# Synchronisation of the down-projection banks between VectorE and ScalarE in the final mixture layer

A Trainium2 kernel in raw Bass, reviewed for correctness before it was run.

## The reference

~~~python
import numpy as np
import jax
import jax.numpy as jnp
def _softmax(x, axis=-1):
    return jax.nn.softmax(x, axis=axis)
def _gelu(x):
    return jax.nn.gelu(x, approximate=True)
def _silu(x):
    return jax.nn.silu(x)
def _sigmoid(x):
    return jax.nn.sigmoid(x)
def _layernorm(x, axis=-1, eps=1e-05):
    m = jnp.mean(x, axis=axis, keepdims=True)
    v = jnp.var(x, axis=axis, keepdims=True)
    return (x - m) / jnp.sqrt(v + eps)
def _scatter_add(tgt, idx, src, axis=0):
    return tgt.at[idx].add(src)
def _segment_sum(src, seg, n):
    return jax.ops.segment_sum(src, seg, n)
kernel_name = 'mk_seq_preln_d2_jaxref_r8_be0096'
def setup_inputs(seed: int=0):
    np.random.seed(seed)
    _w = jnp.asarray
    def _L0_attn_setup():
        import jax, jax.numpy as jnp
        import numpy as np
        HIDDEN_DIM = 128
        NUM_HEADS = 16
        LN_EPS = 1e-06
        def _layernorm(x, scale, bias):
            mu = jnp.mean(x, axis=-1, keepdims=True)
            var = jnp.mean(jnp.square(x - mu), axis=-1, keepdims=True)
            return (x - mu) * jax.lax.rsqrt(var + LN_EPS) * scale + bias
        key = jax.random.key(seed)
        ks = jax.random.split(key, 4)
        B, S, D = (2, 256, HIDDEN_DIM)
        x = jax.random.normal(ks[0], (B, S, D), dtype=jnp.float32)
        scale = 1.0 / np.sqrt(D)
        wq = jax.random.normal(ks[1], (D, HIDDEN_DIM), dtype=jnp.float32) * scale
        wk = jax.random.normal(ks[2], (D, HIDDEN_DIM), dtype=jnp.float32) * scale
        wv = jax.random.normal(ks[3], (D, HIDDEN_DIM), dtype=jnp.float32) * scale
        ln_scale = jnp.ones((D,), dtype=jnp.float32)
        ln_bias = jnp.zeros((D,), dtype=jnp.float32)
        return {'x': x, 'ln_scale': ln_scale, 'ln_bias': ln_bias, 'wq': wq, 'wk': wk, 'wv': wv}
    _L0_attn_in = _L0_attn_setup()
    def _L0_ffn_setup():
        import jax, jax.numpy as jnp
        import numpy as np
        B, S, D, E, H, K = (4, 256, 128, 8, 64, 2)
        key = jax.random.key(seed)
        ks = jax.random.split(key, 11)
        sc = 0.02
        return {'x': jax.random.normal(ks[0], (B, S, D), dtype=jnp.float32), 'gate_W': jax.random.normal(ks[1], (D, E), dtype=jnp.float32) * sc, 'W1': jax.random.normal(ks[2], (E, D, H), dtype=jnp.float32) * sc, 'b1': jnp.zeros((E, H), dtype=jnp.float32), 'W2': jax.random.normal(ks[3], (E, H, D), dtype=jnp.float32) * sc, 'b2': jnp.zeros((E, D), dtype=jnp.float32), 'Ws1': jax.random.normal(ks[4], (D, H), dtype=jnp.float32) * sc, 'bs1': jnp.zeros((H,), dtype=jnp.float32), 'Ws2': jax.random.normal(ks[5], (H, D), dtype=jnp.float32) * sc, 'bs2': jnp.zeros((D,), dtype=jnp.float32), 'route_scale': jnp.ones((), dtype=jnp.float32)}
    _L0_ffn_in = _L0_ffn_setup()
    def _L1_attn_setup():
        import jax, jax.numpy as jnp
        import numpy as np
        B, T, HID = (16, 64, 128)
        NH, NKV, D = (8, 4, 128)
        THETA = 10000.0
        def _rotate_half(x):
            x1, x2 = (x[..., :x.shape[-1] // 2], x[..., x.shape[-1] // 2:])
            return jnp.concatenate((-x2, x1), axis=-1)
        key = jax.random.key(seed)
        k0, k1, k2, k3, k4 = jax.random.split(key, 5)
        s = 0.02
        return {'hidden_states': jax.random.normal(k0, (B, T, HID), dtype=jnp.float32), 'Wq': s * jax.random.normal(k1, (HID, NH * D), dtype=jnp.float32), 'Wk': s * jax.random.normal(k2, (HID, NKV * D), dtype=jnp.float32), 'Wv': s * jax.random.normal(k3, (HID, NKV * D), dtype=jnp.float32), 'Wo': s * jax.random.normal(k4, (NH * D, HID), dtype=jnp.float32)}
    _L1_attn_in = _L1_attn_setup()
    def _L1_ffn_setup():
        import jax, jax.numpy as jnp
        import numpy as np
        ALPHA = 1.702
        LIMIT = 7.0
        EPS = 1e-05
        E = 16
        K = 4
        def _swiglu(h):
            x_glu = jnp.minimum(h[..., ::2], LIMIT)
            x_lin = jnp.clip(h[..., 1::2], LIMIT, LIMIT)
            return x_glu * jax.nn.sigmoid(ALPHA * x_glu) * (x_lin + 1.0)
        key = jax.random.key(seed)
        ks = jax.random.split(key, 7)
        B, T, H, I = (1, 256, 128, 128)
        x = jax.random.normal(ks[0], (B, T, H), jnp.float32)
        scale = jnp.ones((H,), jnp.float32)
        gate_w = jax.random.normal(ks[1], (E, H), jnp.float32) * 0.02
        gate_b = jnp.zeros((E,), jnp.float32)
        mlp1_w = jax.random.normal(ks[2], (E, 2 * I, H), jnp.float32) * 0.02
        mlp1_b = jax.random.normal(ks[3], (E, 2 * I), jnp.float32) * 0.02
        mlp2_w = jax.random.normal(ks[4], (E, H, I), jnp.float32) * 0.02
        mlp2_b = jax.random.normal(ks[5], (E, H), jnp.float32) * 0.02
        return dict(x=x, scale=scale, gate_w=gate_w, gate_b=gate_b, mlp1_w=mlp1_w, mlp1_b=mlp1_b, mlp2_w=mlp2_w, mlp2_b=mlp2_b)
    _L1_ffn_in = _L1_ffn_setup()
    _d = {'L0_attn_x': _L0_attn_in['x'], 'L0_attn_ln_scale': _L0_attn_in['ln_scale'], 'L0_attn_ln_bias': _L0_attn_in['ln_bias'], 'L0_attn_wq': _L0_attn_in['wq'], 'L0_attn_wk': _L0_attn_in['wk'], 'L0_attn_wv': _L0_attn_in['wv'], 'L0_ffn_gate_W': _L0_ffn_in['gate_W'], 'L0_ffn_W1': _L0_ffn_in['W1'], 'L0_ffn_b1': _L0_ffn_in['b1'], 'L0_ffn_W2': _L0_ffn_in['W2'], 'L0_ffn_b2': _L0_ffn_in['b2'], 'L0_ffn_Ws1': _L0_ffn_in['Ws1'], 'L0_ffn_bs1': _L0_ffn_in['bs1'], 'L0_ffn_Ws2': _L0_ffn_in['Ws2'], 'L0_ffn_bs2': _L0_ffn_in['bs2'], 'L0_ffn_route_scale': _L0_ffn_in['route_scale'], 'L1_attn_Wq': _L1_attn_in['Wq'], 'L1_attn_Wk': _L1_attn_in['Wk'], 'L1_attn_Wv': _L1_attn_in['Wv'], 'L1_attn_Wo': _L1_attn_in['Wo'], 'L1_ffn_scale': _L1_ffn_in['scale'], 'L1_ffn_gate_w': _L1_ffn_in['gate_w'], 'L1_ffn_gate_b': _L1_ffn_in['gate_b'], 'L1_ffn_mlp1_w': _L1_ffn_in['mlp1_w'], 'L1_ffn_mlp1_b': _L1_ffn_in['mlp1_b'], 'L1_ffn_mlp2_w': _L1_ffn_in['mlp2_w'], 'L1_ffn_mlp2_b': _L1_ffn_in['mlp2_b']}
    _x0 = _d['L0_attn_x']
    _d['L0_attn_x'] = jax.random.normal(jax.random.fold_in(jax.random.key(seed), 1), (2, 1024, 128), dtype=_x0.dtype)
    del _x0
    return _d
def reference(L0_attn_x, L0_attn_ln_scale, L0_attn_ln_bias, L0_attn_wq, L0_attn_wk, L0_attn_wv, L0_ffn_gate_W, L0_ffn_W1, L0_ffn_b1, L0_ffn_W2, L0_ffn_b2, L0_ffn_Ws1, L0_ffn_bs1, L0_ffn_Ws2, L0_ffn_bs2, L0_ffn_route_scale, L1_attn_Wq, L1_attn_Wk, L1_attn_Wv, L1_attn_Wo, L1_ffn_scale, L1_ffn_gate_w, L1_ffn_gate_b, L1_ffn_mlp1_w, L1_ffn_mlp1_b, L1_ffn_mlp2_w, L1_ffn_mlp2_b):
    def _L0_attn_ref(x, ln_scale, ln_bias, wq, wk, wv):
        import jax, jax.numpy as jnp
        import numpy as np
        HIDDEN_DIM = 128
        NUM_HEADS = 16
        LN_EPS = 1e-06
        def _layernorm(x, scale, bias):
            mu = jnp.mean(x, axis=-1, keepdims=True)
            var = jnp.mean(jnp.square(x - mu), axis=-1, keepdims=True)
            return (x - mu) * jax.lax.rsqrt(var + LN_EPS) * scale + bias
        bs, sl, fdim = x.shape
        h, hd = (NUM_HEADS, HIDDEN_DIM // NUM_HEADS)
        xn = _layernorm(x, ln_scale, ln_bias)
        q = (xn @ wq).reshape(bs, sl, h, hd).transpose(0, 2, 1, 3)
        k = (xn @ wk).reshape(bs, sl, h, hd).transpose(0, 2, 1, 3)
        v = (xn @ wv).reshape(bs, sl, h, hd).transpose(0, 2, 1, 3)
        scores = jnp.einsum('bhid,bhjd->bhij', q, k)
        probs = jax.nn.softmax(scores / jnp.sqrt(jnp.float32(HIDDEN_DIM)), axis=-1)
        out = jnp.einsum('bhij,bhjd->bhid', probs, v)
        out = out.transpose(0, 2, 1, 3).reshape(bs, sl, -1) + xn
        return out
    def _L0_ffn_ref(x, gate_W, W1, b1, W2, b2, Ws1, bs1, Ws2, bs2, route_scale):
        import jax, jax.numpy as jnp
        import numpy as np
        B, S, D, E, H, K = (4, 256, 128, 8, 64, 2)
        scores = jax.nn.sigmoid(x @ gate_W) * route_scale
        topk_scores, topk_idx = jax.lax.top_k(scores, K)
        topk_w = topk_scores / topk_scores.sum(-1, keepdims=True)
        onehot = jax.nn.one_hot(topk_idx, E, dtype=x.dtype)
        gate_full = jnp.einsum('bsk,bske->bse', topk_w, onehot)
        h = jax.nn.gelu(jnp.einsum('bsd,edh->bseh', x, W1) + b1, approximate=False)
        y = jnp.einsum('bseh,ehd->bsed', h, W2) + b2
        expert_out = jnp.einsum('bse,bsed->bsd', gate_full, y)
        shared = jax.nn.gelu(x @ Ws1 + bs1, approximate=False) @ Ws2 + bs2
        return expert_out + shared
    def _L1_attn_ref(hidden_states, Wq, Wk, Wv, Wo):
        import jax, jax.numpy as jnp
        import numpy as np
        B, T, HID = (16, 64, 128)
        NH, NKV, D = (8, 4, 128)
        THETA = 10000.0
        def _rotate_half(x):
            x1, x2 = (x[..., :x.shape[-1] // 2], x[..., x.shape[-1] // 2:])
            return jnp.concatenate((-x2, x1), axis=-1)
        b, t, _ = hidden_states.shape
        q = (hidden_states @ Wq).reshape(b, t, NH, D).transpose(0, 2, 1, 3)
        k = (hidden_states @ Wk).reshape(b, t, NKV, D).transpose(0, 2, 1, 3)
        v = (hidden_states @ Wv).reshape(b, t, NKV, D).transpose(0, 2, 1, 3)
        inv_freq = 1.0 / THETA ** (jnp.arange(0, D, 2, dtype=jnp.float32) / D)
        freqs = jnp.outer(jnp.arange(t, dtype=jnp.float32), inv_freq)
        emb = jnp.concatenate((freqs, freqs), axis=-1)
        cos, sin = (jnp.cos(emb), jnp.sin(emb))
        q = q * cos + _rotate_half(q) * sin
        k = k * cos + _rotate_half(k) * sin
        groups = NH // NKV
        k = jnp.repeat(k, groups, axis=1)
        v = jnp.repeat(v, groups, axis=1)
        scale = 1.0 / jnp.sqrt(jnp.float32(D))
        attn = jnp.einsum('bhtd,bhsd->bhts', q, k) * scale
        causal = jnp.triu(jnp.ones((t, t), dtype=bool), k=1)
        attn = jnp.where(causal, -jnp.inf, attn)
        attn = jax.nn.softmax(attn, axis=-1)
        out = jnp.einsum('bhts,bhsd->bhtd', attn, v)
        out = out.transpose(0, 2, 1, 3).reshape(b, t, NH * D)
        return out @ Wo
    def _L1_ffn_ref(x, scale, gate_w, gate_b, mlp1_w, mlp1_b, mlp2_w, mlp2_b):
        import jax, jax.numpy as jnp
        import numpy as np
        ALPHA = 1.702
        LIMIT = 7.0
        EPS = 1e-05
        E = 16
        K = 4
        def _swiglu(h):
            x_glu = jnp.minimum(h[..., ::2], LIMIT)
            x_lin = jnp.clip(h[..., 1::2], LIMIT, LIMIT)
            return x_glu * jax.nn.sigmoid(ALPHA * x_glu) * (x_lin + 1.0)
        t = x * jax.lax.rsqrt(jnp.mean(x * x, axis=-1, keepdims=True) + EPS) * scale
        g = jnp.einsum('bth,eh->bte', t, gate_w) + gate_b
        vals, idx = jax.lax.top_k(g, K)
        w = jax.nn.softmax(vals, axis=-1)
        route = jnp.sum(jax.nn.one_hot(idx, E, dtype=t.dtype) * w[..., None], axis=-2)
        route_e = jnp.moveaxis(route, -1, 0)
        def step(acc, p):
            w1, b1, w2, b2, r = p
            h = jnp.einsum('bth,ih->bti', t, w1) + b1
            s = _swiglu(h)
            y = jnp.einsum('bti,hi->bth', s, w2) + b2
            return (acc + r[..., None] * y, None)
        acc, _ = jax.lax.scan(step, jnp.zeros_like(x), (mlp1_w, mlp1_b, mlp2_w, mlp2_b, route_e))
        return x + acc
    x = L0_attn_x
    x = x + _L0_attn_ref(_layernorm(x, axis=-1), L0_attn_ln_scale, L0_attn_ln_bias, L0_attn_wq, L0_attn_wk, L0_attn_wv)
    x = x + _L0_ffn_ref(_layernorm(x, axis=-1), L0_ffn_gate_W, L0_ffn_W1, L0_ffn_b1, L0_ffn_W2, L0_ffn_b2, L0_ffn_Ws1, L0_ffn_bs1, L0_ffn_Ws2, L0_ffn_bs2, L0_ffn_route_scale)
    x = x + _L1_attn_ref(_layernorm(x, axis=-1), L1_attn_Wq, L1_attn_Wk, L1_attn_Wv, L1_attn_Wo)
    x = x + _L1_ffn_ref(_layernorm(x, axis=-1), L1_ffn_scale, L1_ffn_gate_w, L1_ffn_gate_b, L1_ffn_mlp1_w, L1_ffn_mlp1_b, L1_ffn_mlp2_w, L1_ffn_mlp2_b)
    return x
_drawn_inputs = setup_inputs
def setup_inputs(seed=0):
    import zlib
    import numpy as np
    out = dict(_drawn_inputs(seed))
    spreads = {'L0_attn_ln_scale': (1.0, 0.2),
     'L0_attn_ln_bias': (0.0, 0.1),
     'L0_ffn_b1': (0.0, 0.8),
     'L0_ffn_b2': (0.0, 0.1),
     'L0_ffn_bs1': (0.0, 0.8),
     'L0_ffn_bs2': (0.0, 0.1),
     'L1_ffn_scale': (1.0, 0.6),
     'L1_ffn_gate_b': (0.0, 0.361)}
    factors = {'L0_attn_wq': 4.023,
     'L0_attn_wk': 3.959,
     'L0_ffn_W1': 7.964,
     'L0_ffn_W2': 7.369,
     'L0_ffn_Ws1': 5.63,
     'L0_ffn_Ws2': 5.073,
     'L1_attn_Wq': 8.0,
     'L1_attn_Wk': 8.0,
     'L1_attn_Wv': 6.576,
     'L1_attn_Wo': 6.353,
     'L1_ffn_mlp1_b': 24.996,
     'L1_ffn_mlp2_b': 25.868}
    for name, (base, spread) in spreads.items():
        noise = np.random.default_rng([zlib.crc32(name.encode()), seed]).standard_normal(out[name].shape)
        drawn = base * np.exp(spread * noise) if base else spread * noise
        out[name] = jnp.asarray(drawn.astype(out[name].dtype))
    for name, factor in factors.items():
        out[name] = (out[name] * factor).astype(out[name].dtype)
    return out
~~~

## The kernel before

This version failed with a data race:

~~~text
PsumBankConflict: PSUM bank conflict (core 0): DVE READ(m1_down0) and the earlier Activation READ(m1_down0) both use PSUM bank 3, partitions 0-31, and nothing orders them: the earlier instruction is Activation instruction #958 and engine DVE is only synchronized with Activation instructions through #954. Two engines may not access one 2048-byte PSUM bank within the same 32-partition quadrant at the same time, reads included and whether or not their bytes overlap (here partitions 0-127 on Activation and 0-127 on DVE): the bank is one single-ported RAM per partition and the hardware does not arbitrate. On trn2 the NEFF runs to completion and NRT reports TRAINIUM_NC_ERROR_TYPE_PSUM_COLLISION (NRT_EXEC_COMPLETED_WITH_ERR, code 1004), a colliding read can return corrupted data and a colliding Activation or DVE write is mostly dropped; measured for every pairing of a PE write, an Activation read or write and a DVE read or write in one block, clean across quadrants and across banks. Order the two with a semaphore wait, or put them on different banks. (neuron-cc's scheduler fences such pairs, in a pass concourse does not run; Tile serializes the accesses to each PSUM bank.)
Prior Instruction I-10749 : ACT Activation wait:S[down_ready]>=1 out=[dt.float32@m1_scaled_set:[[256, 128], [1, 128]]] in=[dt.float32@m1_down0_set+384:[[512, 128], [1, 128]], 0, dt.float32@m1_side_set+48:[[256, 128], [1, 1]], 0] func=ActivationFunctionType.Copy  update:S[scaled_ready]++1
[cut]
~~~

Parts that the change does not touch are left out, as marked.

~~~python
import math
from contextlib import ExitStack
import concourse.bass as bass
from concourse import mybir
F32 = mybir.dt.float32
BF16 = mybir.dt.bfloat16
F32R = mybir.dt.float32r
ALU = mybir.AluOpType
ACT = mybir.ActivationFunctionType
AX_X = mybir.AxisListType.X
P = 128
B, S, D = 2, 1024, 128
T = B * S
NT = T // P
TB = S // P
CH = 512
NCH = T // CH
H0, HD0 = 16, 8
NPAIR = B * H0 // 2
NST = 6 * HD0
SHIFTS = 2 * NST
VW = 32
H1, KV1, D1 = 8, 4, 128
GQ = H1 // KV1
E0, K0, F0 = 8, 2, 64
E1, K1, F1 = 16, 4, 128
ALPHA, LIMIT = 1.702, 7.0
LOW, HIGH = -3.0e38, 3.0e38
# ... lines 29 to 75 left out
STACKS = 4
# ... lines 77 to 86 left out
def layer0_project(nc, t, d):
    ctx = ExitStack()
    with ctx:
        def sb(name, shape, dt=F32):
            return ctx.enter_context(nc.sbuf_tensor(name, shape, dt))
        def sem(name):
            return ctx.enter_context(nc.semaphore(name))
# ... lines 94 to 100 left out
        tr_bank = [ctx.enter_context(nc.psum_tensor(f"l0_tr{i}", [P, CH], F32)) for i in range(4)]
        banks = [ctx.enter_context(nc.psum_tensor(f"l0_bank{i}", [P, CH], F32)) for i in range(4)]
# ... lines 103 to 110 left out
        NW = 8
# ... lines 112 to 221 left out
MAX_LEAD = 22
PROB_STEPS = 4
def layer0_attention(nc, t):
    assert 20 <= MAX_LEAD <= 26 and MAX_LEAD % 2 == 0
    TILES = 2 * TB
    TURN_AT = (2 * TILES - MAX_LEAD) // 2 + 1
    ctx = ExitStack()
    with ctx:
        def sb(name, shape, dt=F32):
            return ctx.enter_context(nc.sbuf_tensor(name, shape, dt))
        def ps(name, shape):
            return ctx.enter_context(nc.psum_tensor(name, shape, F32))
        def sem(name):
            return ctx.enter_context(nc.semaphore(name))
# ... lines 236 to 467 left out
def layer0_mixture(nc, t, d):
    NP0 = E0 * F0 // P
    NU = NP0 + 1
    pad = E0 + 8 - K0
    ctx = ExitStack()
    with ctx:
        def sb(name, shape, dt=F32):
            return ctx.enter_context(nc.sbuf_tensor(name, shape, dt))
        def ps(name, shape, dt=F32):
            return ctx.enter_context(nc.psum_tensor(name, shape, dt))
        def sem(name):
            return ctx.enter_context(nc.semaphore(name))
# ... lines 480 to 518 left out
        NW = 14
        ORDER = [NP0] + list(range(NP0))
# ... lines 521 to 695 left out
QB = 4
BLOCKS = [(b, q, half) for b in range(B) for half in reversed(range(TB // QB)) for q in range(GQ)]
NB = len(BLOCKS)
NS = NB * QB
TURNS = [(k, j) for k in range(NB) for j in range(QB * (BLOCKS[k][2] + 1))]
NTURN = len(TURNS)
TURNED_BY = [sum(1 for k, _ in TURNS if k <= block) for block in range(NB)]
NPROJ = 2 + 2 * GQ + 2
NROT = NPROJ - 2
USE_LAG = 2
# ... lines 706 to 748 left out
def layer1_attention(nc, t, d):
    SLOTS = 4
    ctx = ExitStack()
    with ctx:
        def sb(name, shape, dt=F32):
            return ctx.enter_context(nc.sbuf_tensor(name, shape, dt))
        def ps(name, shape):
            return ctx.enter_context(nc.psum_tensor(name, shape, F32))
        def sem(name):
            return ctx.enter_context(nc.semaphore(name))
# ... lines 759 to 782 left out
        DIRECT = 4
# ... lines 784 to 1087 left out
GLU_TOP = LIMIT / (1.0 + math.exp(-ALPHA * LIMIT))
def layer1_mixture(nc, t, d, out):
    pad = E1 + 8 - K1
    SIDE = LIMIT + 1.0
    UNITS = E1 + 1
    N = NCH * UNITS
    LOADED = 4
    GROUPS = E1 // LOADED
    QT = CH // P
    OWN = 3
    HID, DOWN, GATED = 3, 3, 4
    ctx = ExitStack()
    with ctx:
        def sb(name, shape, dt=F32):
            return ctx.enter_context(nc.sbuf_tensor(name, shape, dt))
        def ps(name, shape, dt=F32):
            return ctx.enter_context(nc.psum_tensor(name, shape, dt))
        def sem(name):
            return ctx.enter_context(nc.semaphore(name))
        normed = sb("m1_normed", [P, NT, D])
        in_part = [sb(f"m1_inT{i}", [P, T], F32R) for i in range(2)]
        moments = Moments(sb, "m1_token")
        first_inverse = sb("m1_first_inverse", [P, NT])
        second_root = sb("m1_second_root", [P, NT])
        scaleT = sb("m1_scaleT", [P, 1])
        gate_w, gate_b = sb("m1_gate_w", [P, E1]), sb("m1_gate_b", [P, E1])
        gate_part = [sb(f"m1_gate_part{i}", [P, E1], F32R) for i in range(2)]
        w1 = sb("m1_w1", [P, E1, F1])
        w1_part = [sb(f"m1_w1_part{i}", [P, E1, F1], F32R) for i in range(2)]
        w2 = sb("m1_w2", [P, E1, D])
        b1, b2 = sb("m1_b1", [P, E1]), sb("m1_b2", [E1, D])
        padded = sb("m1_padded", [P, NT, pad])
        marked = sb("m1_marked", [P, NT, pad])
        top, wanted = sb("m1_top", [P, NT, 8]), sb("m1_wanted", [P, NT, 8])
        weight, powers = sb("m1_weight", [P, NT, E1]), sb("m1_powers", [P, NT, E1])
        side = sb("m1_side", [P, NT, E1])
        total = sb("m1_total", [P, 2, NT])
        weightT = sb("m1_weightT", [E1, T])
        gated = sb("m1_gated", [P, GATED, CH])
        scaled = sb("m1_scaled", [P, 2, D])
        hid_bank = [ps(f"m1_hid{i}", [P, CH]) for i in range(HID)]
        down_bank = [ps(f"m1_down{i}", [P, QT, D]) for i in range(DOWN)]
        turn_bank = ps("m1_turn", [P, CH])
        gate_bank = ps("m1_gate", [P, NT, E1])
        w_in, dve_step, root_asked, root_given = sem("w_in"), sem("dve_step"), sem("root_asked"), sem("root_given")
        up_in = [sem(f"up_in{i}") for i in range(GROUPS)]
        down_in = [sem(f"down_in{i}") for i in range(GROUPS)]
        low_set, gate_split, w_split = sem("low_set"), sem("gate_split"), sem("w_split")
        normed_ready, tr_ready, tr_high, tr_low = sem("normed_ready"), sem("tr_ready"), sem("tr_high"), sem("tr_low")
        residual_ready, gate_ready = sem("residual_ready"), sem("gate_ready")
        exp_asked, exp_given, weight_ready = sem("exp_asked"), sem("exp_given"), sem("weight_ready")
        wT_ready, wT_out = sem("wT_ready"), sem("wT_out")
        hid_ready, glu_ready, clamped = sem("hid_ready"), sem("glu_ready"), sem("clamped")
        down_ready, summed, scaled_ready, added = sem("down_ready"), sem("summed"), sem("scaled_ready"), sem("added")
        stored = sem("stored")
        NW = 5
        ROUTED = [slice(0, QT), slice(QT, NT)]
        NORMALISE_AT, TURN_AT, LOWER_AT = {1: 1, 2: 2, 3: 3}, {3: 1, 5: 2, 7: 3}, {4: 1, 6: 2, 8: 3}
        GATE_AT, ORDER_AT, MARK_AT, ASK_AT, WEIGH_AT = 9, 10, 11, 12, 13
        RESIDUAL_AT, TURN_WEIGHT_AT = {12: 1, 14: 2, 15: 3}, {14: 1, 15: 2, 16: 3}
        SPLIT_AT = {1: 2, 4: 3}
        def expert(n):
            return n // UNITS * E1 + min(n % UNITS, E1)
        def unit_of(u):
            return u // E1 * UNITS + u % E1
        with nc.Block() as block:
            @block.sync
            def _(sp):
                def load(dst, src):
                    sp.dma_start(dst, src).then_inc(w_in, 16)
                def load_up(g):
                    rows = slice(g * LOADED * P, (g + 1) * LOADED * P)
                    sp.dma_start(w1[:, g * LOADED:(g + 1) * LOADED, :],
                                 d["L1_ffn_mlp1_w"][rows, :].rearrange("(e p) f -> p e f", p=P)).then_inc(up_in[g], 16)
                def load_down(g):
                    rows = slice(g * LOADED * P, (g + 1) * LOADED * P)
                    sp.dma_start(w2[:, g * LOADED:(g + 1) * LOADED, :],
                                 d["L1_ffn_mlp2_w"][rows, :].rearrange("(e p) f -> p e f", p=P)).then_inc(down_in[g], 16)
                load(scaleT[:, :], d["L1_ffn_scale"].rearrange("(p a) -> p a", a=1))
                load(gate_w[:, :], d["L1_ffn_gate_w"])
                load_up(0)
                load(gate_b[:, :], d["L1_ffn_gate_b"].partition_broadcast(P))
                load(b1[:, :], d["L1_ffn_mlp1_b"])
                load(b2[:, :], d["L1_ffn_mlp2_b"])
                load_down(0)
                for g in range(1, GROUPS):
                    load_up(g)
                    load_down(g)
                for c in range(NCH):
                    sp.wait_ge(summed, (c + 1) * UNITS * OWN)
                    sp.wait_ge(added, (c + 1) * UNITS)
                    b, first = c // (NCH // B), c % (NCH // B) * CH
                    sp.dma_start(out[b, first:first + CH, :].rearrange("(t p) d -> p t d", p=P),
                                 t.x[:, QT * c:QT * (c + 1), :]).then_inc(stored, 16)
                sp.wait_ge(stored, 16 * NCH)
            @block.gpsimd
            def _(pool):
                pool.memset(padded[:, :, E1:pad], LOW).then_inc(low_set, 1)
                pool.memset(wanted[:, :, K1:8], LOW).then_inc(low_set, 1)
                pool.wait_ge(w_in, 16 * NW)
                pool.tensor_copy(gate_part[0][:, :], gate_w[:, :]).then_inc(gate_split, 1)
                pool.wait_ge(gate_split, 1)
                pool.tensor_tensor(gate_part[1][:, :], gate_w[:, :], gate_part[0][:, :].bitcast(F32), ALU.subtract).then_inc(gate_split, 1)
                def split_up(g):
                    of = slice(g * LOADED, (g + 1) * LOADED)
                    pool.wait_ge(up_in[g], 16)
                    pool.tensor_copy(w1_part[0][:, of, :], w1[:, of, :]).then_inc(w_split, 1)
                    pool.wait_ge(w_split, 2 * g + 1)
                    pool.tensor_tensor(w1_part[1][:, of, :], w1[:, of, :], w1_part[0][:, of, :].bitcast(F32), ALU.subtract).then_inc(w_split, 1)
                def clamp(u):
                    pool.wait_ge(glu_ready, u + 1)
                    pool.tensor_scalar(gated[:, u % GATED, :], gated[:, u % GATED, :], GLU_TOP, None, ALU.min).then_inc(clamped, 1)
                split_up(0)
                split_up(1)
                clamp(0)
                for n in range(N):
                    c, e = divmod(n, UNITS)
                    if c == 0 and e in SPLIT_AT:
                        split_up(SPLIT_AT[e])
                    if e < E1 and expert(n) + 1 < NCH * E1:
                        clamp(expert(n) + 1)
                    if e == 0:
                        pool.wait_ge(residual_ready, c + 1)
                    else:
                        pool.wait_ge(added, n)
                    pool.wait_ge(scaled_ready, n + 1)
                    xs = t.x[:, QT * c + OWN, :]
                    pool.tensor_tensor(xs, xs, scaled[:, n % 2, :], ALU.add).then_inc(added, 1)
            @block.vector
            def _(dve):
                chain = Chain(dve, dve_step)
                def find(r):
                    tiles = range(ROUTED[r].start, ROUTED[r].stop)
                    of = ROUTED[r]
                    for tile in tiles:
                        last = dve.bn_stats(moments.raw[:, tile, :], t.x[:, tile, :])
                    chain.after(last)
                    for tile in tiles:
                        last = dve.bn_aggr(moments.both[:, tile, :], moments.raw[:, tile, :])
                    chain.after(last)
                    dve.tensor_scalar(moments.of_root[:, of], moments.variance[:, of], 1e-5, None, ALU.add).then_inc(root_asked, 1)
                    dve.wait_ge(root_given, 2 * r + 1)
                    chain.after(dve.reciprocal(first_inverse[:, of], moments.root[:, of]))
                    chain.after(dve.tensor_tensor(moments.of_root[:, of], first_inverse[:, of], first_inverse[:, of], ALU.mult))
                    chain.after(dve.tensor_tensor(moments.of_root[:, of], moments.of_root[:, of], moments.variance[:, of], ALU.mult))
                    dve.tensor_scalar(moments.of_root[:, of], moments.of_root[:, of], 1e-5, None, ALU.add).then_inc(root_asked, 1)
                    dve.wait_ge(root_given, 2 * r + 2)
                    chain.after(dve.reciprocal(moments.inverse[:, of], second_root[:, of]))
                    chain.after(dve.tensor_tensor(moments.inverse[:, of], moments.inverse[:, of], first_inverse[:, of], ALU.mult))
                def normalise_chunk(c):
                    for tile in range(QT * c, QT * (c + 1)):
                        last = dve.tensor_scalar(normed[:, tile, :], t.x[:, tile, :], moments.both[:, tile, 0:1],
                                                 moments.inverse[:, tile:tile + 1], ALU.subtract, ALU.mult)
                    last.then_inc(normed_ready, 1)
                def lower(c):
                    cols = slice(c * CH, (c + 1) * CH)
                    dve.wait_ge(tr_high, c + 1)
                    dve.scalar_tensor_tensor(out=in_part[1][:, cols], in0=turn_bank[:, :], scalar=scaleT[:, 0:1],
                                             in1=in_part[0][:, cols].bitcast(F32), op0=ALU.mult, op1=ALU.subtract).then_inc(tr_low, 1)
                def order_experts(r):
                    of = ROUTED[r]
                    count = of.stop - of.start
                    dve.wait_ge(gate_ready, r + 1)
                    chain.after(dve.tensor_tensor(padded[:, of, 0:E1], gate_bank[:, of, :],
                                                  gate_b[:, :].unsqueeze(1).broadcast_to([P, count, E1]), ALU.add))
                    for tile in range(of.start, of.stop):
                        last = dve.max(out=top[:, tile, :], in_=padded[:, tile, 0:E1])
                    chain.after(last)
                    chain.after(dve.tensor_copy(wanted[:, of, 0:K1], top[:, of, 0:K1]))
                def mark_experts(r):
                    of = ROUTED[r]
                    for tile in range(of.start, of.stop):
                        last = dve.match_replace(out=marked[:, tile, :], in_to_replace=wanted[:, tile, :],
                                                 in_values=padded[:, tile, :], imm_value=HIGH)
                    chain.after(last)
                def ask_powers(r):
                    of = ROUTED[r]
                    count = of.stop - of.start
                    dve.tensor_tensor(weight[:, of, :], padded[:, of, 0:E1],
                                      top[:, of, 0].unsqueeze(2).broadcast_to([P, count, E1]), ALU.subtract).then_inc(exp_asked, 1)
                    chain.after(dve.tensor_scalar(marked[:, of, 0:E1], marked[:, of, 0:E1], HIGH, None, ALU.is_equal))
                def weigh(r):
                    of = ROUTED[r]
                    count = of.stop - of.start
                    dve.wait_ge(exp_given, r + 1)
                    chain.after(dve.tensor_tensor(weight[:, of, :], powers[:, of, :], marked[:, of, 0:E1], ALU.mult))
                    chain.after(dve.reduce_sum(total[:, 0, of], weight[:, of, :], AX_X))
                    chain.after(dve.reciprocal(total[:, 1, of], total[:, 0, of]))
                    chain.after(dve.tensor_tensor(weight[:, of, :], weight[:, of, :],
                                                  total[:, 1, of].unsqueeze(2).broadcast_to([P, count, E1]), ALU.mult))
                    last = dve.tensor_scalar(side[:, of, :], weight[:, of, :], SIDE, None, ALU.mult)
                    last.then_inc(weight_ready, 1)
                    dve.wait_ge(weight_ready, r + 1)
                def add_input(c):
                    for tile in range(QT * c, QT * (c + 1)):
                        last = dve.scalar_tensor_tensor(out=t.x[:, tile, :], in0=normed[:, tile, :], scalar=second_root[:, tile:tile + 1],
                                                        in1=t.x[:, tile, :], op0=ALU.mult, op1=ALU.add)
                    last.then_inc(residual_ready, 1)
                def sum_up(n):
                    c, e = divmod(n, UNITS)
                    dve.wait_ge(down_ready, n + 1)
                    if e == 0:
                        dve.wait_ge(residual_ready, c + 1)
                    for k in range(OWN):
                        tile = QT * c + k
                        if e:
                            dve.wait_ge(summed, OWN * (n - 1) + k + 1)
                        scale = side[:, tile, e:e + 1] if e < E1 else 1.0
                        dve.scalar_tensor_tensor(out=t.x[:, tile, :], in0=down_bank[n % DOWN][:, k, :], scalar=scale,
                                                 in1=t.x[:, tile, :], op0=ALU.mult, op1=ALU.add).then_inc(summed, 1)
                find(0)
                normalise_chunk(0)
                dve.wait_ge(w_in, 16 * NW)
                lower(0)
                dve.wait_ge(low_set, 2)
                order_experts(0)
                mark_experts(0)
                ask_powers(0)
                find(1)
                weigh(0)
                add_input(0)
                for n in range(N):
                    sum_up(n)
                    if n in NORMALISE_AT:
                        normalise_chunk(NORMALISE_AT[n])
                    if n in LOWER_AT:
                        lower(LOWER_AT[n])
                    if n == ORDER_AT:
                        order_experts(1)
                    if n == MARK_AT:
                        mark_experts(1)
                    if n == ASK_AT:
                        ask_powers(1)
                    if n == WEIGH_AT:
                        weigh(1)
                    if n in RESIDUAL_AT:
                        add_input(RESIDUAL_AT[n])
            @block.scalar
            def _(act):
                def roots(r):
                    of = ROUTED[r]
                    act.wait_ge(root_asked, 2 * r + 1)
                    act.activation(moments.root[:, of], moments.of_root[:, of], ACT.Sqrt).then_inc(root_given, 1)
                    act.wait_ge(root_asked, 2 * r + 2)
                    act.activation(second_root[:, of], moments.of_root[:, of], ACT.Sqrt).then_inc(root_given, 1)
                def raise_in(c):
                    act.wait_ge(tr_ready, c + 1)
                    act.activation(in_part[0][:, c * CH:(c + 1) * CH], turn_bank[:, :], ACT.Copy, scale=scaleT[:, 0:1]).then_inc(tr_high, 1)
                def exponentiate(r):
                    of = ROUTED[r]
                    act.wait_ge(exp_asked, r + 1)
                    act.activation(powers[:, of, :], weight[:, of, :], ACT.Exp).then_inc(exp_given, 1)
                def take_weight(c):
                    act.wait_ge(wT_ready, c + 1)
                    act.activation(weightT[:, c * CH:(c + 1) * CH], turn_bank[0:E1, :], ACT.Copy).then_inc(wT_out, 1)
                def glu(u):
                    act.wait_ge(hid_ready, u + 1)
                    if u >= GATED:
                        act.wait_ge(down_ready, unit_of(u - GATED) + 1)
                    act.activation(gated[:, u % GATED, :], hid_bank[u % HID][:, :], ACT.Gelu_apprx_sigmoid,
                                   bias=b1[:, u % E1:u % E1 + 1]).then_inc(glu_ready, 1)
                roots(0)
                act.wait_ge(w_in, 16 * NW)
                raise_in(0)
                exponentiate(0)
                roots(1)
                glu(0)
                glu(1)
                take_weight(0)
                act.wait_ge(weight_ready, 1)
                for n in range(N):
                    c, e = divmod(n, UNITS)
                    if e < E1 and expert(n) + 2 < NCH * E1:
                        glu(expert(n) + 2)
                    if n in TURN_AT:
                        raise_in(TURN_AT[n])
                    if n == ASK_AT:
                        exponentiate(1)
                    if n in TURN_WEIGHT_AT:
                        take_weight(TURN_WEIGHT_AT[n])
                    if n == UNITS:
                        act.wait_ge(weight_ready, 2)
                    act.wait_ge(down_ready, n + 1)
                    if n >= 2:
                        act.wait_ge(added, n - 1)
                    scale = side[:, QT * c + OWN, e:e + 1] if e < E1 else 1.0
                    act.activation(scaled[:, n % 2, :], down_bank[n % DOWN][:, OWN, :], ACT.Copy, scale=scale).then_inc(scaled_ready, 1)
            @block.tensor
            def _(pe):
                def turn_in(c):
                    pe.wait_ge(normed_ready, c + 1)
                    if c == 1:
                        pe.wait_ge(wT_out, 1)
                    if c >= 2:
                        pe.wait_ge(tr_low, c)
                    transpose_tiles(pe, turn_bank, normed, t.identity[:, :], c).then_inc(tr_ready, 1)
                def gate(r):
                    pe.wait_ge(tr_high, ROUTED[r].stop // QT)
                    pe.wait_ge(tr_low, ROUTED[r].stop // QT)
                    for tile in range(ROUTED[r].start, ROUTED[r].stop):
                        cols = slice(tile * P, (tile + 1) * P)
                        pe.matmul(gate_bank[:, tile, :], in_part[0][:, cols], gate_part[0][:, :], start=True, stop=False)
                        pe.matmul(gate_bank[:, tile, :], in_part[0][:, cols], gate_part[1][:, :], start=False, stop=False)
                        last = pe.matmul(gate_bank[:, tile, :], in_part[1][:, cols], gate_part[0][:, :], start=False, stop=True)
                    last.then_inc(gate_ready, 1)
                def turn_weight(c):
                    pe.wait_ge(weight_ready, 1 if c == 0 else 2)
                    if c == 1:
                        pe.wait_ge(tr_low, NCH)
                    if c >= 2:
                        pe.wait_ge(wT_out, c)
                    for k in range(QT):
                        last = pe.transpose(turn_bank[0:E1, k * P:(k + 1) * P], weight[:, QT * c + k, :], t.identity[:, :])
                    last.then_inc(wT_ready, 1)
                def up(u):
                    c, e = divmod(u, E1)
                    cols = slice(c * CH, (c + 1) * CH)
                    if c == 0 and e % LOADED == 0:
                        pe.wait_ge(w_split, 2 * (e // LOADED + 1))
                    if e == 0:
                        pe.wait_ge(tr_low, c + 1)
                    if u >= HID:
                        pe.wait_ge(glu_ready, u - HID + 1)
                    bank = hid_bank[u % HID]
                    pe.matmul(bank[:, :], w1_part[0][:, e, :], in_part[0][:, cols], start=True, stop=False)
                    pe.matmul(bank[:, :], w1_part[1][:, e, :], in_part[0][:, cols], start=False, stop=False)
                    pe.matmul(bank[:, :], w1_part[0][:, e, :], in_part[1][:, cols], start=False, stop=True).then_inc(hid_ready, 1)
                def down(n):
                    c, e = divmod(n, UNITS)
                    if n >= DOWN:
                        pe.wait_ge(summed, OWN * (n - DOWN + 1))
                        pe.wait_ge(scaled_ready, n - DOWN + 1)
                    if e < E1:
                        if c == 0 and e % LOADED == 0:
                            pe.wait_ge(down_in[e // LOADED], 16)
                        pe.wait_ge(clamped, expert(n) + 1)
                    else:
                        pe.wait_ge(wT_out, c + 1)
                    for k in reversed(range(QT)):
                        if e < E1:
                            left, right = gated[:, expert(n) % GATED, k * P:(k + 1) * P], w2[:, e, :]
                        else:
                            left, right = weightT[:, (QT * c + k) * P:(QT * c + k + 1) * P], b2[:, :]
                        last = pe.matmul(down_bank[n % DOWN][:, k, :], left, right, start=True, stop=True)
                    last.then_inc(down_ready, 1)
                turn_in(0)
                pe.wait_ge(gate_split, 2)
                gate(0)
                pe.wait_ge(w_in, 16 * NW)
                up(0)
                up(1)
                turn_weight(0)
                for n in range(N):
                    c, e = divmod(n, UNITS)
                    if e < E1 and expert(n) + 2 < NCH * E1:
                        up(expert(n) + 2)
                    if n in TURN_AT:
                        turn_in(TURN_AT[n])
                    if n == GATE_AT:
                        gate(1)
                    if n in TURN_WEIGHT_AT:
                        turn_weight(TURN_WEIGHT_AT[n])
                    down(n)
def two_layers(nc, d, out):
    t = Tensors()
    ctx = ExitStack()
    with ctx:
        def sb(name, shape, dt=F32):
            return ctx.enter_context(nc.sbuf_tensor(name, shape, dt))
        t.x = sb("x", [P, NT, D])
        t.identity = sb("identity", [P, P])
        t.mask32 = sb("mask32", [P, P])
        t.rope = sb("rope", [P, 4, S])
        t.values0 = sb("values0", [P, B * H0 * TB * HD0])
        t.attn0 = sb("attn0", [P, B * H0 * TB * HD0])
        t.parts_dram = [nc.dram_tensor(f"{name}_parts", (3, B * P, S), BF16, kind="Internal").ap() for name in ("q", "k")]
        with ExitStack() as early:
            def early_sb(name, shape, dt=F32):
                return early.enter_context(nc.sbuf_tensor(name, shape, dt))
            t.normed0 = early_sb("normed0", [P, NT, D])
            t.affine0 = early_sb("affine0", [P, 2, D])
            t.q_stack = [early_sb(f"q_stack{i}", [P, S], BF16) for i in range(STACKS)]
            t.k_stack = [[early_sb(f"k_stack{i}_{x}", [P, S], BF16) for x in range(2)] for i in range(STACKS)]
            layer0_project(nc, t, d)
            layer0_attention(nc, t)
        layer0_mixture(nc, t, d)
        layer1_attention(nc, t, d)
        layer1_mixture(nc, t, d, out)
def shape_constants():
    import numpy as np
    f32 = np.float32
    half = (np.arange(0, D1, 2, dtype=f32) / f32(D1)).astype(f32)
    inverse_frequency = (f32(1.0) / np.power(f32(10000.0), half)).astype(f32)
    angle = np.outer(np.arange(S, dtype=f32), inverse_frequency).astype(f32)
    cos, sin = np.cos(angle).T, np.sin(angle).T
    cos, sin = np.concatenate([cos, cos]), np.concatenate([-sin, sin])
    scale = f32(1.0) / np.sqrt(f32(D1))
    rope = np.stack([cos * scale, sin * scale, cos, sin]).astype(f32)
    spread0 = np.zeros((3, E0, E0 * F0 // P, P), f32)
    for e in range(E0):
        m, side = divmod(e, 2)
# ... lines 1489 to 1492 left out
def kernel(**inputs):
# ... lines 1494 to 1509 left out
    for name, a in arrays.items():
        a = np.ascontiguousarray(a)
        given[f"in_{name}"] = a
        d[name] = nc.dram_tensor(f"in_{name}", a.shape, my.dt.from_np(a.dtype), kind="ExternalInput").ap()
    out = nc.dram_tensor("out_0", (B, S, D), F32, kind="ExternalOutput").ap()
# ... lines 1515 to 1518 left out
~~~

## The change

Each down-projection unit of the last mixture leaves four token tiles in one PSUM bank. ScalarE scales the fourth tile into SBUF for GPSIMD to add, and VectorE accumulates the other three into the residual directly. The change makes VectorE start its part of unit `n` once ScalarE has finished reading that bank, so the two engines take turns on it. PE, GPSIMD and the rest of the unit schedule stay as they were.

~~~diff
--- before.py
+++ after.py
@@ -1284,9 +1284,9 @@
                                                         in1=t.x[:, tile, :], op0=ALU.mult, op1=ALU.add)
                     last.then_inc(residual_ready, 1)
                 def sum_up(n):
                     c, e = divmod(n, UNITS)
-                    dve.wait_ge(down_ready, n + 1)
+                    dve.wait_ge(scaled_ready, n + 1)
                     if e == 0:
                         dve.wait_ge(residual_ready, c + 1)
                     for k in range(OWN):
                         tile = QT * c + k
~~~

## The check

The check is the build for the chip, then a run in the instruction-level simulator with its race detector on. The run must end, and the outputs must be finite and agree with the reference within bounds. The ways it can end:

A. it passes
B. a data race: two accesses to the same memory (SBUF, PSUM or DRAM) that nothing orders, a PSUM bank conflict among them
C. a semaphore race: a wait that different increments can meet, or an increment or clear that is not ordered with a wait and can change what the wait sees
D. deadlock or hang: instructions wait on each other for ever, whether the build finds the cycle, the simulator stops, or the run times out
E. NaN or inf turns up in an output or on the way
F. wrong values: finite, but they differ from the reference by more than the check allows
G. a read of memory that was never written or still holds another tile's data, or an access out of bounds
H. the build refuses the kernel: no space, an operand or instruction that the hardware rules do not allow, or a check of the builder such as low-precision accumulation
I. the chip stops the program with an error

## The review, before the run

**The bank conflict.** `sum_up(n)` now opens with `dve.wait_ge(scaled_ready, n + 1)`. Only ScalarE increments `scaled_ready`, once per unit, on the activation that reads `down_bank[n % DOWN][:, OWN, :]`. VectorE therefore reads bank `n % 3` after ScalarE's read of it. ScalarE may move on to unit `n + 1`, but that is another bank. The reported collision (offset 48 in `m1_side`, so tile 3, e = 0, n = 0) is closed.

**PE to VectorE data.** The direct wait on `down_ready` is gone. ScalarE waits `down_ready >= n + 1` before the activation, so the order holds transitively.

**Bank reuse.** `down(n)` waits `summed >= 3*(n-2)` and `scaled_ready >= n-2`, which covers both readers of unit n-3. Safe.

**Other buffers.**
- `scaled` has two slots. ScalarE waits `added >= n-1` before it reuses one. Safe.
- `t.x`: VectorE owns tiles 0 to 2 of a chunk and GPSIMD tile 3. `residual_ready` orders `add_input` before both. Safe.
- `gated`: a reuse waits for the down matmul of four experts earlier, which itself waited on `clamped`. Safe.
- `turn_bank`: `tr_high` puts ScalarE's read before VectorE's. `tr_low` and `wT_out` hold PE's next write. Safe.
- PSUM: 3 + 3 + 1 + 1 = 8 banks. Fits, and is unchanged.

**New cycles.** This place deserves the least trust. VectorE's unit `n` now needs everything ScalarE does in its own trip `n` before the scaling activation. Each such wait must be met by VectorE work placed before `sum_up(n)`.

- `raise_in(1)` at n = 3 needs `turn_in(1)`, which needs `normalise_chunk(1)`, issued after `sum_up(1)`. Fine.
- `raise_in(2)` at n = 5 needs `normalise_chunk(2)` (after unit 2) and `lower(1)` (after unit 4). Fine.
- `raise_in(3)` at n = 7 needs `normalise_chunk(3)` (after unit 3) and `lower(2)` (after unit 6). Fine.
- `glu(expert(n) + 2)` needs `hid_ready` and older `down_ready` values, all reachable.
- `take_weight(1)` at n = 14 needs `weight_ready = 2`, from `weigh(1)` after unit 13. Fine taken alone.
- `exponentiate(1)` at n = `ASK_AT` = 12 does not close.

**The trip at n = 12.** ScalarE runs `if n == ASK_AT: exponentiate(1)`, which is `act.wait_ge(exp_asked, 2)`. This comes before the scaling activation of unit 12, so `scaled_ready` stands at 12 (units 0 to 11).

`exp_asked` stands at 1, from `ask_powers(0)`. Its second increment is in `ask_powers(1)`, which VectorE issues under `if n == ASK_AT`, after `sum_up(12)`.

`sum_up(12)` now waits `scaled_ready >= 13`. VectorE waits for ScalarE's activation of unit 12, and ScalarE waits for VectorE's `ask_powers(1)`. Both streams are in order, and no other engine increments either semaphore.

GPSIMD is also held at `scaled_ready >= 13`. PE can finish `down(12)` and `down(13)`, then stops in `turn_weight(1)` at n = 14, where it needs `weight_ready = 2`. Sync waits for `summed >= 51`. Nothing can break the cycle.

Under the old wait, `sum_up(12)` needed only `down_ready >= 13` from PE, so the same placement at n = 12 was live.

**Anything earlier?** The earlier run had reached unit 0 of this mixture, so the preceding layers ran without a report. Units 0 to 11 show no unordered pair in the code shown. Numerics are unchanged.

A repair keeps the wait and breaks the cycle. ScalarE could run `exponentiate(1)` after its unit-12 activation, or VectorE could issue `ask_powers(1)` before `sum_up(12)`.

A 2%, B 2%, C 0.5%, D 94%, E 0.3%, F 0.5%, G 0.2%, H 0.3%, I 0.2%.

Forecast: D

## The result

The version deadlocked.

~~~text
DeadlockException: Deadlock detected!
simulate(): machine quiescent with 8 timeline(s) still parked — deadlock:
  core 0 I-10313: parked on SemWait { wait: SyncWait { sync_type: semaphore, id: 231, ant_name: Some("scaled_ready"), wait_mode: sem_ge_imm, wait_value: Some(13), wait_reg: None }, receive_overhead_ns: 11 }
  core 0 I-10824: parked on SemWait { wait: SyncWait { sync_type: semaphore, id: 221, ant_name: Some("exp_asked"), wait_mode: sem_ge_imm, wait_value: Some(2), wait_reg: None }, receive_overhead_ns: 8 }
  core 0 I-10826: parked on DeviceAcquire { device: Engine { engine: Activation, component: WAIT_STAGE }, role: OTHER, parts: DeviceParts { mask: 65535, mode: 0 } }
  core 0 I-11399: parked on SemWait { wait: SyncWait { sync_type: semaphore, id: 223, ant_name: Some("weight_ready"), wait_mode: sem_ge_imm, wait_value: Some(2), wait_reg: None }, receive_overhead_ns: 12 }
  core 0 I-9706: parked on SemWait { wait: SyncWait { sync_type: semaphore, id: 230, ant_name: Some("summed"), wait_mode: sem_ge_imm, wait_value: Some(51), wait_reg: None }, receive_overhead_ns: 0 }
  core 0 I-9808: parked on SemWait { wait: SyncWait { sync_type: semaphore, id: 231, ant_name: Some("scaled_ready"), wait_mode: sem_ge_imm, wait_value: Some(13), wait_reg: None }, receive_overhead_ns: 35 }
  core 0 I-9810: parked on DeviceAcquire { device: Engine { engine: Pool, component: WAIT_STAGE }, role: OTHER, parts: DeviceParts { mask: 65535, mode: 0 } }
  core 0 I-9812: parked on DeviceAcquire { device: Engine { engine: Pool, component: WAIT_STAGE }, role: OTHER, parts: DeviceParts { mask: 65535, mode: 0 } }
  Core 0: ACT waits for DVE, DVE waits for ACT.
  The program has branches, so an instruction said to be still to come may never run.
  Core 0: ACT is stuck at I-10824 (Activation, kernel.py:1339): exp_asked (Sem221) is 1 and must be >= 2. DVE I-10319 (TensorTensor, kernel.py:1266) would add 1, but comes 4 instructions after I-10313, where DVE is stuck.
  Core 0: DVE is stuck at I-10313 (EventSemaphore, just before kernel.py:1296): scaled_ready (Sem231) is 12 and must be >= 13. ACT I-10827 (Activation, kernel.py:1374) would add 1, but comes 2 instructions after I-10824, where ACT is stuck; 55 more instructions would add to it.
  Core 0: PL is stuck at I-9808 (TensorTensor, kernel.py:1215): scaled_ready (Sem231) is 12 and must be >= 13. ACT I-10827 (Activation, kernel.py:1374) would add 1, but comes 2 instructions after I-10824, where ACT is stuck; 55 more instructions would add to it.
[cut]
~~~

## The repair

A later version passed the same check. Against the failing version:

~~~diff
--- before.py
+++ after.py
@@ -1355,19 +1355,19 @@
                 glu(1)
                 take_weight(0)
                 act.wait_ge(weight_ready, 1)
                 for n in range(N):
                     c, e = divmod(n, UNITS)
                     if e < E1 and expert(n) + 2 < NCH * E1:
                         glu(expert(n) + 2)
                     if n in TURN_AT:
                         raise_in(TURN_AT[n])
-                    if n == ASK_AT:
+                    if n == ASK_AT + 1:
                         exponentiate(1)
                     if n in TURN_WEIGHT_AT:
                         take_weight(TURN_WEIGHT_AT[n])
                     if n == UNITS:
                         act.wait_ge(weight_ready, 2)
                     act.wait_ge(down_ready, n + 1)
                     if n >= 2:
                         act.wait_ge(added, n - 1)
                     scale = side[:, QT * c + OWN, e:e + 1] if e < E1 else 1.0
~~~

## Why

**Code order on each side.** On VectorE, trip `n` of the loop is `sum_up(n)` first, and the side tasks after it. `ask_powers(1)` therefore stands behind `sum_up(12)`, under `if n == ASK_AT`, with `ASK_AT` equal to 12.

On ScalarE, trip `n` runs the side tasks first and the scaling activation last. `exponentiate(1)` therefore stands ahead of the unit-12 activation that ends in `.then_inc(scaled_ready, 1)`.

**What the change did.** `sum_up(n)` used to open with `dve.wait_ge(down_ready, n + 1)`, which PE meets. It now opens with `dve.wait_ge(scaled_ready, n + 1)`, which only the last step of ScalarE's trip `n` meets. Everything ScalarE does earlier in trip `n` must then be possible without VectorE passing `sum_up(n)`.

**Where that fails.** After units 0 to 11, `scaled_ready` is 12. ScalarE enters trip 12 and reaches `act.wait_ge(exp_asked, r + 1)` with `r` equal to 1, so it needs 2. `ask_powers(0)` has given 1. The second increment is in `ask_powers(1)`.

VectorE is at the head of `sum_up(12)` and needs `scaled_ready >= 13`. The 13th increment is ScalarE's unit-12 activation, which is behind `exponentiate(1)`. So VectorE waits for an instruction behind ScalarE's stop, and ScalarE waits for one behind VectorE's stop.

The tool reports the same numbers: `exp_asked (Sem221) is 1 and must be >= 2`, and `scaled_ready (Sem231) is 12 and must be >= 13`. Its "55 more instructions would add to it" also fits: `N` is 4 × 17 = 68, and units 13 to 67 are 55.

**The other parked engines are victims.** GPSIMD waits for the same `scaled_ready` value of 13. PE waits for `weight_ready` 2, which `turn_weight(1)` asks for and which comes from `weigh(1)` after `sum_up(13)`. Sync waits for `summed` 51, which is 17 units of 3 tiles.

**The repair.** Its one changed line makes ScalarE test `if n == ASK_AT + 1:`. `exponentiate(1)` now runs in trip 13, after the unit-12 activation has raised `scaled_ready` to 13. VectorE passes `sum_up(12)`, issues `ask_powers(1)`, and `exp_asked` reaches 2.

The later tasks still fit. `weigh(1)` follows `sum_up(13)`, which follows ScalarE's trip 13, in which `exp_given` reaches 2 before the unit-13 activation. `weight_ready` can then reach 2 in time for `turn_weight(1)` and `take_weight(1)` in trip 14.

This is a cure. The `scaled_ready` wait that orders the two bank reads is still there, no wait was weakened, and the version passed the same check with the race detector on.

**What the evidence does not settle.** The version before the change stopped on the bank conflict, so no run shows it getting past unit 12. By the code, its `sum_up(12)` needed from other engines only `down_ready` 13, which PE gives, and the cycle was absent. Issuing `ask_powers(1)` on VectorE before `sum_up(12)` would also break the cycle by the code (not run).

## On a chip

The harm would be real: the two instruction streams wait for increments that lie behind each other's stop, and no other engine supplies either one. The Trainium skill's "Debugging Trainium Hangs" names an unsatisfiable set of semaphore waits as a cause of kernel hangs, ended by the execution timeout; that this kernel would hang follows from its code, and no chip run is shown.

## The review in hindsight

The review was right, in both the letter and the place. The deciding step was its rule that each wait ScalarE meets before the scaling activation "must be met by VectorE work placed before `sum_up(n)`", applied to the side tasks of the ScalarE loop one by one. The list left out `take_weight(2)`, `take_weight(3)` and the `weight_ready` wait at `UNITS`, which by the code are all met by work issued earlier. `raise_in` at 3, 5 and 7 and `take_weight(1)` at 14 passed. `exponentiate(1)` at 12 did not, because its source sits in the same trip on VectorE, behind the new wait.

The values it gave for `exp_asked`, `scaled_ready`, `weight_ready` and `summed` are those in the report, and it listed GPSIMD, PE and sync as held rather than as causes. Its first suggested repair, running `exponentiate(1)` after the unit-12 activation, is in effect the one that passed. Its second, moving `ask_powers(1)` earlier, was not run. No real flaw shows.

## What to carry to other kernels

When a wait is moved from one producer's semaphore to another's, list everything the new producer does in the same trip before its increment, and check that none of it needs work the waiting engine issues after the wait. Two engines that share a trip constant for a request and its answer are in danger when the answering one places side tasks before its main step, the asking one places them after, and the asking one's main step waits for the answering one's. A fix for a PSUM bank conflict by a semaphore wait adds an ordering edge, so the whole wait graph has to be walked again, at the rare trips as well as the first.
